# A change to a kernel

A Trainium2 kernel in raw Bass. Each change is traced through the code before it is run; then its result is given, and at the end why.

## The inputs

From the reference program:

~~~python
kernel_name = 'mk_seq_preln_d1_jaxref_r4_95ad8f'
~~~

The reference program's inputs, by name, type and shape:

~~~text
L0_attn_hidden_states: float32 [1, 2048, 512]
L0_attn_Wq: float32 [512, 512]
L0_attn_Wk: float32 [512, 512]
L0_attn_Wv: float32 [512, 512]
L0_attn_Wb: float32 [512, 8]
L0_attn_conv_q: float32 [512, 4]
L0_attn_conv_k: float32 [512, 4]
L0_attn_conv_v: float32 [512, 4]
L0_attn_norm_w: float32 [64]
L0_attn_Wo: float32 [512, 512]
L0_ffn_gate_w: float32 [16, 512]
L0_ffn_expert_up_w: float32 [16, 704, 512]
L0_ffn_expert_down_w: float32 [16, 512, 352]
L0_ffn_shared_up_w: float32 [1408, 512]
L0_ffn_shared_down_w: float32 [512, 704]
~~~

## The kernel

This version passes the check below. Parts that the changes do not touch are left out, as marked.

~~~python
from contextlib import ExitStack
import concourse.bass as bass
from concourse import mybir
F32 = mybir.dt.float32
I32 = mybir.dt.int32
ALU = mybir.AluOpType
ACT = mybir.ActivationFunctionType
AX = mybir.AxisListType
P = 128
T, D = 2048, 512
H, DH = 8, 64
NT = T // P
DC = D // P
HH = H // 2
TAPS = 4
HALO = TAPS - 1
E = 16
# ... lines 18 to 31 left out
HB = C // 2
# ... lines 33 to 43 left out
TPG = GN // P
# ... lines 45 to 77 left out
def local_routing(dve, link, linked, lg, z, sc, rank, sel, mx, sm, gs, grank, gsel, tri, pa, pb, s_z, s_e, s_sel, lo, n, part):
# ... lines 79 to 88 left out
    def ties_of_earlier(m, k):
        b = pb[:, 0:m * k * k].rearrange("p (t e j) -> p t e j", e=k, j=k)
        link(dve.tensor_tensor(b, b, tri[:, 0:k, 0:k].unsqueeze(1).to_broadcast([P, m, k, k]), ALU.mult))
    def count(out, m, k):
        link(dve.tensor_tensor(pa[:, 0:m * k * k], pa[:, 0:m * k * k], pb[:, 0:m * k * k], ALU.add))
# ... lines 94 to 109 left out
    if part == 2:
        linked()
        beats(gs[:, at, :], pa, G, ALU.is_gt)
        beats(gs[:, at, :], pb, G, ALU.is_equal)
# ... lines 114 to 124 left out
    if 4 <= part < 4 + ranks:
        four = slice(lo + TPG * ((part - 4) // 2), lo + TPG * ((part - 4) // 2) + TPG)
        linked()
        if part % 2 == 0:
            beats(sc[:, four, :], pa, E, ALU.is_gt)
            beats(sc[:, four, :], pb, E, ALU.is_equal)
# ... lines 131 to 147 left out
def least(eng, sem, n):
    if n > 0:
        eng.wait_ge(sem, n)
def attention(nc, es, x_d, wq_d, wk_d, wv_d, wb_d, cq_d, ck_d, cv_d, nw_d, wo_d, gw_d, shu_d, shd_d, region, wsh,
# ... lines 152 to 154 left out
    def sem(name):
        return es.enter_context(nc.semaphore(name))
# ... lines 157 to 181 left out
    wb, cw, nw = sb("wb", [P, DC, H]), sb("cw", [P, 3 * DC, TAPS]), sb("nw", [P, 1])
# ... lines 183 to 188 left out
    th, sk, ske, rk, rs, hb, ssq = (sb(n, [P, 2 * H]) for n in ("th", "sk", "ske", "rk", "rs", "hb", "ssq"))
    sqk = [sb(f"sqk{i}", [P, 2 * H]) for i in range(2)]
    ng = [sb(f"ng{i}", [P, 2 * H]) for i in range(4)]
    qe = [sb(f"qe{i}", [P, 2 * H]) for i in range(4)]
    vh = [sb(f"vh{i}", [P, D]) for i in range(VH_RING)]
    NP = [sb(f"NP{i}", [P, H * C]) for i in range(NP_RING)]
    TT = [sb(f"TT{i}", [P, H * C]) for i in range(TT_RING)]
    PT = [sb(f"PT{i}", [P, H * C]) for i in range(2)]
    LX, LT = route["keep"][:, 0:HB * HB], route["keep"][:, HB * HB:2 * HB * HB]
    xg, sa, ssg = sh["xg"], sh["sa"], sh["ssg"]
    s_wup, s_wdn, s_xgl, s_sgp, s_sup, s_ssg, s_sa, s_sdn, s_sacc = (sh[n] for n in (
        "w_up", "w_down", "xg_loaded", "gate_psum", "up_psum", "silu", "gated", "down_psum", "added"))
    pa, pb, zc = sb("prod_a", [P, 1024]), sb("prod_b", [P, 1024]), sb("zc", [P, 256])
    Wt = sb("Wt", [P, H * HB])
    Rs, Us, S = sb("Rs", [P, D]), sb("Us", [P, D]), sb("S", [P, HH * DH])
    osb, osq = [sb(f"osb{i}", [P, D]) for i in range(2)], sb("osq", [P, D])
    so, ro = sb("so", [P, H]), sb("ro", [P, H])
    oT = sb("oT", [P, DC, P])
    x2r, x2n = [sb(f"x2r{i}", [P, D]) for i in range(2)], [sb(f"x2n{i}", [P, D]) for i in range(2)]
    st2, mv2, r2, nm2 = sb("st2", [P, 6]), sb("mv2", [P, 2]), sb("r2", [P, 1]), sb("nm2", [P, 1])
    x2g = sb("x2g", [P, DC, P])
    nd_d = dram("gram_blocks", (NT, 4 * H, HB * HB))
    vd_d, td_d = dram("inverse_turned", (DC, P, HB * HB)), dram("inverse_rows", (DC, P, HB * HB))
    def bank(name, n=1):
        return es.enter_context(nc.psum_tensor(name, [P, n, D], F32))
    pProj, pS, pT0, pT1, pG, pC = bank("pProj"), bank("pS"), bank("pT0"), bank("pT1"), bank("pG", 2), bank("pC", 2)
    s_xl, s_no, s_la, s_x2l, s_x2s, s_xns, s_shl, s_shs = ([sem(f"{n}{i}") for i in range(2)] for n in (
# ... lines 216 to 224 stand in the diff
     s_x2Tp, s_x2g, s_lgp, s_lg, s_QS, s_hb, s_ske, s_ng, c_dve, c_pool, c_conv) = (sem(n) for n in (
         "ln1_stats", "ln1_rstd", "xn_ready", "xnT_psum", "xnT_ready", "beta_psum", "tanh_done", "proj_psum", "raw_ready",
         "halo_ready", "conv_done", "silu_done", "k_tok_psum", "k_tok_ready", "k_squared", "k_sums",
         "q_tok_psum", "q_squared", "q_sums", "v_tok_psum", "v_ready", "coefs", "q_coefs", "gram_psum", "gram_scaled",
         "P_psum", "P_ready", "inverse_done", "W_psum", "W_ready", "X_psum", "X_ready", "TT_scaled",
         "R_psum", "R_ready", "U_psum", "U_ready", "O_psum", "O_ready", "S_psum", "S_ready", "o_squared", "o_sums",
         "on_ready", "oT_psum", "oT_ready", "y_psum", "x2_ready", "ln2_stats", "ln2_rstd", "x2n_ready",
         "x2nT_psum", "x2nT_ready", "logit_psum", "logits_ready", "QS_psum", "beta_halves", "k_sums_eps", "ng_ready", "dve_chain", "pool_chain", "conv_chain"))
    def pair_ok(p):
        return 0 <= p < PAIRS
    def opening(u, s):
        return SLOTS * (u + 6) + s
    def place(p, i):
        if p >= 2:
            return 3 * DC * p + i
        return DC * p + i if i < DC else 2 * DC * (p + 1) + i - DC
    def chunk(n):
        if n >= 6 * DC:
            return divmod(n, 3 * DC)
        if n < 2 * DC:
            return divmod(n, DC)
        p, i = divmod(n - 2 * DC, 2 * DC)
        return p, i + DC
    EARLY = 9 * DC
    INVERT = 21
    ROUTE_AT, ROUTE_PARTS = (NT - TPG + 2, 2), 5 + 2 * (NG - 1)
    def tile_ok(t):
        return 0 <= t < NT
# ... lines 253 to 271 left out
    def heads_of(ap, t, w=DH):
        one = ap[:, H * (t % 2):H * (t % 2) + H]
# ... lines 274 to 279 left out
        whole = buf[:, :] if len(buf.shape) == 2 else buf
        return bass.AP(whole.tensor, whole.offset + off, [list(whole.ap[0])] + [list(d) for d in dims])
    with nc.Block() as block:
        @block.sync
        def _(sp):
            xv = x_d.rearrange("b (t p) d -> (b t) p d", p=P)
            av, nv = acc_d.rearrange("(t p) d -> t p d", p=P), x2n_d.rearrange("(t p) d -> t p d", p=P)
            ov = out.rearrange("b (t p) d -> (b t) p d", p=P)
            rows = xs_d.rearrange("(q p) (c n) -> q p c n", p=P, c=DC)
            zeroed = [0]
            def load_x(t):
                least(sp, s_xTp, t - 1)
                sp.dma_start(xin[t % 2][:, :], xv[t]).then_inc(s_xl[t % 2], 16)
            def store_gram(t):
                sp.wait_ge(s_N, t + 1)
                for b in range(4):
                    lane = nd_d[t][H * b:H * b + H, :].rearrange("g (i k) -> i g k", k=HB)
                    sp.dma_start(lane, block_rows(NP[t % NP_RING], b)[:, :, HB * (b % 2):HB * (b % 2) + HB])\
                        .then_inc(s_no[t % 2], 16)
            def load_lanes(t):
                b = t // 4
                sp.wait_ge(s_no[t % 2], 64 * (t // 2 + 1))
                least(sp, s_I, b - 1)
# ... lines 303 to 310 stand in the diff
                    lanes = slice(4 * H * (t % 4) + H * b, 4 * H * (t % 4) + H * b + H)
                    at = slice(HB * (b % 2), HB * (b % 2) + HB)
                    sp.dma_start(block_rows(TT[t % TT_RING], b)[:, :, at],
                                 vd_d[t // 4][lanes, :].rearrange("g (j i) -> j g i", i=HB)).then_inc(s_tt[t % TT_RING], 16)
                    if b % 2 == 0:
                        sp.dma_start(block_rows(NP[t % NP_RING], b)[:, :, 0:HB],
                                     td_d[t // 4][lanes, :].rearrange("g (i k) -> i g k", k=HB))\
                            .then_inc(s_tt[t % TT_RING], 16)
            def load_shared_up(i):
                cols_ = slice(0, 5 * P) if i == 0 else slice(5 * P, UPCOLS)
                sp.dma_start(wsh["up"][:, :, cols_], shu_d.rearrange("(c p) n -> p c n", p=P)[:, :, cols_]).then_inc(s_wup[i], 16)
            def load_shared_down():
                for i in range(2):
                    sp.dma_start(wsh["down"][EDGE * i:EDGE * i + EDGE, 0, :], shd_d[0:EDGE, :]).then_inc(s_wdn, 16)
                sp.dma_start(wsh["down"][:, 1:UNITS, :], shd_d[EDGE:SI, :].rearrange("(c p) n -> p c n", p=P)).then_inc(s_wdn, 16)
            def load_group(gr):
                sp.wait_ge(s_xts, 16 * TPG * (gr + 1))
                for i in range(TPG):
                    sp.dma_start(xg[gr % 2][:, :, P * i:P * i + P],
                                 xT_d[TPG * gr + i].rearrange("p (c n) -> p c n", c=DC)).then_inc(s_xgl[gr % 2], 16)
            def load_sums(j):
                sp.wait_ge(s_x2s[j % 2], 16 * (j // 2 + 1))
                sp.dma_start(sq[j % 2][:, :], av[j]).then_inc(s_shl[j % 2], 16)
            def zero_rows():
                if zeroed[0] < NQ:
                    sp.dma_start(rows[zeroed[0]], zeros[:, :].unsqueeze(1).to_broadcast([P, DC, RW // DC])).then_inc(s_zeroed, 16)
# ... lines 337 to 339 left out
            order = ((1, wk_d), (2, wv_d), (0, wq_d))
            sp.dma_start(w3[:, 1], wk_d.rearrange("(c p) n -> p c n", p=P)).then_inc(s_w3[1], 16)
            sp.dma_start(wb[:, :, :], wb_d.rearrange("(c p) n -> p c n", p=P)).then_inc(s_wload, 16)
            for i, w in enumerate((cq_d, ck_d, cv_d)):
                sp.dma_start(cw[:, DC * i:DC * i + DC, :], w.rearrange("(c p) n -> p c n", p=P)).then_inc(s_wload, 16)
            for i, w in order[1:]:
                sp.dma_start(w3[:, i], w.rearrange("(c p) n -> p c n", p=P)).then_inc(s_w3[i], 16)
            for i in range(2):
                sp.dma_start(nw[DH * i:DH * i + DH, :], nw_d.rearrange("(p o) -> p o", o=1)).then_inc(s_wo, 16)
            sp.dma_start(wo[:, :, :], wo_d.rearrange("(c p) n -> p c n", p=P)).then_inc(s_wo, 16)
            sp.dma_start(gw[:, :, :], gw_d.rearrange("(c p) n -> p c n", p=P)).then_inc(s_wo, 16)
            sp.wait_ge(s_const, 5)
            sp.wait_ge(s_init, TT_RING)
            for u in range(FIRST, LAST):
                even = u % 2 == 0
                for s in range(SLOTS):
                    if s == 0:
                        p = (u + 8) // 2
                        if even and pair_ok(p) and p > 0:
                            load_x(2 * p)
                            load_x(2 * p + 1)
                        if tile_ok(u - 2):
# ... lines 362 to 384 stand in the diff
                        v = u - 2
                        sp.wait_ge(s_x2n, v + 1)
                        sp.dma_start(nv[v], x2n[v % 2][:, :]).then_inc(s_xns[v % 2], 16)
                        sp.wait_ge(s_x2g, v + 1)
                        sp.dma_start(xT_d[v], x2g[:, :, :]).then_inc(s_xts, 16)
                    if s == 3 and tile_ok(u):
                        least(sp, s_x2n, u - 1)
                        least(sp, s_x2s[u % 2], 16 * (u // 2))
                        sp.dma_start(x2r[u % 2][:, :], xv[u]).then_inc(s_x2l[u % 2], 16)
# ... lines 394 to 405 stand in the diff
                        load_shared_up(0)
                    if u == 11 and s == 0:
                        sp.wait_ge(s_silu, 3 * DC * PAIRS)
                        load_group(0)
                    if u == 12 and s == 0:
                        load_shared_up(1)
                    if u == 13 and s == 0:
                        load_shared_down()
                        load_group(1)
                    if u == 12 and s == 0:
                        sp.wait_ge(s_kss, NT)
                        sp.wait_ge(s_qss, NT)
                        for j in range(2):
                            load_sums(j)
                    for j in range(EARLY_TILES):
                        if fill_slot(u, s) == event_slot(down_end(j)) + 1:
                            sp.wait_ge(s_sacc, j + 1)
                            sp.dma_start(ov[j], sq[j % 2][:, :]).then_inc(s_shs[j % 2], 16)
# ... lines 424 to 430 stand in the diff
                sp.wait_ge(s_x2s[par], 16 * NT // 2)
                sp.wait_ge(s_xns[par], 16 * NT // 2)
                sp.wait_ge(s_shs[par], 16 * EARLY_TILES // 2)
                sp.wait_ge(s_xgl[par], 16 * TPG)
            sp.wait_ge(s_xts, 16 * NT)
            sp.wait_ge(s_zeroed, 16 * NQ)
        @block.gpsimd
        def _(pool):
            links = [0]
            def link(ins):
                ins.then_inc(c_pool, 1)
                links[0] += 1
                pool.wait_ge(c_pool, links[0])
            pool.memset(ident[:, :], 0.0).then_inc(s_const, 1)
            pool.memset(causal[:, :], 1.0).then_inc(s_const, 1)
            pool.memset(zeros[:, :], 0.0).then_inc(s_const, 1)
            pool.memset(nhalf[:, :], -0.5).then_inc(s_zero, 1)
            pool.memset(raw[:, :, 0:HALO], 0.0).then_inc(s_halo, 3)
            pool.wait_ge(s_const, 3)
            pool.affine_select(out=ident[:, :], in_=ident[:, :], compare_op=ALU.not_equal, fill=1.0,
                               base=0, pattern=[[-1, P]], channel_multiplier=1).then_inc(s_const, 1)
            for c in range(2):
                link(pool.affine_select(out=causal[cols(c, C), :], in_=causal[cols(c, C), :], compare_op=ALU.is_ge, fill=0.0,
                                        base=0, pattern=[[1, C]], channel_multiplier=-1))
            pool.memset(nhalf[:, :], -0.5).then_inc(s_const, 1)
            pool.memset(route["tri"][:, :, :], 1.0).then_inc(s_zero, 1)
            pool.wait_ge(s_zero, 2)
            pool.affine_select(out=route["tri"][:, :, :], in_=route["tri"][:, :, :], compare_op=ALU.is_gt, fill=0.0,
                               base=0, pattern=[[1, E], [-1, E]], channel_multiplier=0).then_inc(s_zero, 1)
            pool.wait_ge(s_const, 5)
# ... lines 461 to 490 left out
            def o_norm(t):
# ... lines 492 to 495 left out
                link(pool.tensor_tensor(ro[:, :], ro[:, :], qe[t // 2 % 4][:, H * (t % 2):H * (t % 2) + H], ALU.add))
                link(pool.tensor_tensor(ro[:, :], ro[:, :], nhalf[:, 0:H], ALU.pow))
                o = by_head(osb[t % 2][:, :])
                pool.tensor_tensor(o, o, ro[:, :].unsqueeze(2).to_broadcast([P, H, DH]), ALU.mult).then_inc(s_on, 1)
# ... lines 500 to 506 left out
            for u in range(FIRST, LAST):
                even = u % 2 == 0
                for s in range(SLOTS):
                    if s == 0:
                        if tile_ok(u):
                            scale_inverse(u)
                        if tile_ok(u - 2):
                            rstd2(u - 2)
                        if not even and pair_ok((u + 7) // 2) and u != -5:
                            rstd1((u + 7) // 2)
                    if s == 1 and tile_ok(u - 1):
# ... lines 518 to 528 left out
                    if s == 0 and not even and pair_ok((u + 5) // 2) and u != -3:
                        beta_halves((u + 5) // 2)
                    if s == 2 and not even and pair_ok((u + 5) // 2) and u != -3:
                        k_lengths((u + 5) // 2)
                    if s == 2 and even and pair_ok((u + 6) // 2) and u + 6 > 2:
                        halo((u + 6) // 2, 2)
                    if s == 4 and even and pair_ok((u + 4) // 2) and u != -4:
                        q_coefs((u + 4) // 2)
                    if s == 5 and not even and pair_ok((u + 7) // 2) and u + 7 > 2:
# ... lines 538 to 540 left out
        def _(act):
# ... lines 542 to 552 left out
            def tanh(p):
                act.wait_ge(s_bp, p + 1)
                least(act, s_hb, p)
                act.activation(th[:, :], pT0[:, 0, 0:2 * H], ACT.Tanh, scale=0.5).then_inc(s_th, 1)
# ... lines 557 to 590 left out
            def w_copy(t):
                act.wait_ge(s_Wp, t + 1)
                least(act, s_Xp, t)
                for c in range(2):
                    r = slice(C * c, C * c + HB)
                    act.activation(Wt[r, :], pT1[r, 0, 0:H * HB], ACT.Copy).then_inc(s_W, 1)
            def x_copy(t):
                act.wait_ge(s_Xp, t + 1)
                for c in range(2):
                    r = slice(C * c, C * c + HB)
                    act.activation(TT[t % TT_RING][r, :].rearrange("p (g n) -> p g n", n=C)[:, :, HB:C],
                                   pT1[r, 0, 0:H * HB].rearrange("p (g n) -> p g n", n=HB), ACT.Copy).then_inc(s_X, 1)
# ... lines 603 to 629 left out
            def x2T_copy(t):
                act.wait_ge(s_x2Tp, t + 1)
                least(act, s_lgp, t)
                least(act, s_xts, 16 * t)
# ... lines 634 to 645 left out
            act.wait_ge(s_wload, 4 * 16)
            act.wait_ge(s_S0, 1)
            for u in range(FIRST, LAST):
                even = u % 2 == 0
                pk = (u + 6) // 2
                old = (u + 4) // 2
                new = (u + 7) // 2
                for s in range(SLOTS):
                    if tile_ok(u) and s in (2, 5):
                        s_copy(u, s // 3)
                        o_copy(u, s // 3)
                    if even and pair_ok(pk):
                        raw_copy(3 * DC * pk + s)
                    if not even and pair_ok((u + 5) // 2):
                        raw_copy(3 * DC * ((u + 5) // 2) + SLOTS + s)
                    if tile_ok(u) and s in (1, 4):
                        u_copy(u, s // 3)
                    if tile_ok(u) and s == 0:
                        x_copy(u)
                    if even and s == 0 and pair_ok(pk) and pk != 1:
# ... lines 666 to 676 left out
                    if even and s == 1 and pair_ok(old):
                        silu(3 * DC * old + 10)
                        silu(3 * DC * old + 11)
                    if even and s in (3, 5) and pair_ok(pk):
                        for g in range(2):
                            silu(3 * DC * pk + s - 3 + g)
                    if not even and s in (1, 3, 5) and pair_ok((u + 5) // 2):
                        for g in range(2):
                            silu(3 * DC * ((u + 5) // 2) + 3 + s + g)
                    if even and s in (2, 3) and pair_ok(old) and old > 0:
                        q_squares(2 * old + s - 2)
                    if not even and pair_ok((u + 5) // 2) and s in (0, 1) and u != -3:
                        k_rows(u + 5 + s)
                    if not even and pair_ok(new) and new != 1:
# ... lines 691 to 694 left out
                    if s == 0 and tile_ok(u - 1):
                        o_square(u - 1)
                    if s == 1 and tile_ok(u - 2):
                        make_x2n(u - 2)
                    if s == 2 and tile_ok(u - 2):
                        x2T_copy(u - 2)
                    if s == 3 and tile_ok(u - 1):
                        oT_copy(u - 1)
                    if s == 5 and tile_ok(u + 1):
# ... lines 704 to 710 left out
        def _(pe):
# ... lines 712 to 727 left out
            def betas(p):
                pe.wait_ge(s_xnT, 2 * p + 2)
                if p == 0:
                    pe.wait_ge(s_wload, 4 * 16)
                if p == 1:
                    pe.wait_ge(s_ksq, 2)
                for h in range(2):
                    for k in range(DC):
                        mm = pe.matmul(pT0[:, 0, H * h:H * h + H], xnT[p % 2][:, k, cols(h, P)], wb[:, k, :],
# ... lines 737 to 782 left out
            def gram(t, u):
                p = t // 2
                least(pe, s_N, t)
                if t % 2 == 0:
                    least(pe, s_PT, capped(u + 2))
                for n in range(HH):
                    for c in range(2):
                        for f in range(2):
                            kk = kq[p % KQ_RING][half(f), n, tok(t, c)]
                            mm = pe.matmul(pG[cols(c, C), f, cols(n)], kk, kk, start=True, stop=True)
                mm.then_inc(s_G, 1)
# ... lines 794 to 802 left out
            def merge_w(t):
                pe.wait_ge(s_tt[t % TT_RING], 96 * (t // TT_RING + 1))
                least(pe, s_x2, t - 1)
                for g in range(H):
# ... lines 807 to 811 left out
            def merge_x(t):
                pe.wait_ge(s_W, 2 * t + 2)
                for g in range(H):
# ... lines 815 to 865 left out
            def out_proj(t):
                pe.wait_ge(s_oT, t + 1)
                if t == 0:
                    pe.wait_ge(s_wos, DC)
# ... lines 870 to 922 left out
            def shared_down_edge(j):
                gr, i = divmod(j, TPG)
                rows = slice(EDGE * (j % 2), EDGE * (j % 2) + EDGE)
                if i == 0:
                    pe.wait_ge(s_edge, gr + 1)
# ... lines 928 to 952 left out
            pe.wait_ge(s_const, 5)
            pe.wait_ge(s_S0, 1)
# ... lines 955 to 957 left out
            mm.then_inc(s_zS, 1)
            for u in range(FIRST, LAST):
                even = u % 2 == 0
                pk = (u + 6) // 2
                pq = (u + 5) // 2
                old = (u + 4) // 2
                new = (u + 7) // 2
                for s in range(SLOTS):
                    if tile_ok(u) and s in (0, 3):
                        hop_r(u, s // 3)
                    if tile_ok(u) and s in (2, 5):
                        hop_o(u, s // 3)
                    if s == 1 and tile_ok(u + 1):
                        scores(u + 1)
                    if even and pair_ok(pk):
                        project(3 * DC * pk + s)
                    if not even and pair_ok(pq):
                        project(3 * DC * pq + SLOTS + s)
                    if tile_ok(u) and s in (1, 4):
# ... lines 977 to 981 left out
                    if opening(u, s) in (10, 11):
                        kT(opening(u, s) - 8)
                    if opening(u, s) in (9, 11, 13, 15):
                        gram((opening(u, s) - 9) // 2, u)
                    if opening(u, s) in (14, 15):
                        vT_turn(opening(u, s) - 14)
                    if opening(u, s) in (18, 19):
                        qT(opening(u, s) - 18)
                    if s == 0:
                        if tile_ok(u):
                            merge_x(u)
                        if even and pair_ok(pk) and pk != 1:
                            betas(pk)
                        if not even and pair_ok(pq) and pq != 1:
                            kT(2 * pq)
                    if s == 1:
                        if not even and pair_ok(pq) and pq != 1:
                            kT(2 * pq + 1)
                        if tile_ok(u - 3):
                            gate(u - 3)
                    if s == 2:
                        if tile_ok(u - 2):
# ... lines 1004 to 1016 stand in the diff
                        if tile_ok(u - 1):
                            out_proj(u - 1)
                        if even and pair_ok(old) and old > 0:
# ... lines 1020 to 1032 stand in the diff
        @block.vector
        def _(dve):
            links, convs = [0], [0]
            def link(ins):
                ins.then_inc(c_dve, 1)
                links[0] += 1
            def linked():
                dve.wait_ge(c_dve, links[0])
            def ln1_stats(p):
                least(dve, s_r1, p)
                for i in range(2):
                    dve.wait_ge(s_xl[i], 16 * (p + 1))
                    link(dve.bn_stats(st1[:, i, :], xin[i][:, :]))
                linked()
                for i in range(2):
                    dve.bn_aggr(mv1[:, i, :], st1[:, i, :]).then_inc(s_st1, 1)
            def conv(g):
                dve.wait_ge(s_raw, 2 * (g + 2))
                for j in range(TAPS - 1):
                    if j:
                        dve.wait_ge(c_conv, convs[0])
                    for h in range(2):
                        i = chunk(g + h)[1]
# ... lines 1056 to 1064 left out
            def k_sums(t):
                dve.wait_ge(s_ksq, t + 1)
                least(dve, s_ske, t // 2)
                dve.tensor_reduce(sk[:, cols(t % 2, H)], by_head(sq[t % 2][:, :]), AX.X, ALU.add).then_inc(s_kss, 1)
# ... lines 1069 to 1079 left out
            def q_sums(t):
                dve.wait_ge(s_qsq, t + 1)
                least(dve, s_qe, t // 2)
                dve.tensor_reduce(ssq[:, cols(t % 2, H)], by_head(sq[t % 2][:, :]), AX.X, ALU.add).then_inc(s_qss, 1)
            def make_v(t):
# ... lines 1085 to 1087 left out
                dve.tensor_tensor(by_head(vh[t % VH_RING][:, :]), by_head(pT0[:, 0, :]),
                                  sqk[t // 2 % 2][:, cols(t % 2, H)].unsqueeze(2).to_broadcast([P, H, DH]), ALU.mult)\
                   .then_inc(s_vh, 1)
            def scale_gram(t):
                dve.wait_ge(s_G, t + 1)
                dve.wait_ge(s_ng, t // 2 + 1)
                least(dve, s_Xp, t - NP_RING + 1)
                dve.tensor_tensor(half_major(NP[t % NP_RING][:, :]), two_banks(pG), heads_of(ng[t // 2 % 4], t), ALU.mult)\
                   .then_inc(s_N, 1)
# ... lines 1097 to 1125 left out
            def seed(b, i):
                M = LA[b % 2]
                if i == 1:
                    link(dve.tensor_copy(grid(LX, 1, (264, 4)), grid(M, 32, (264, 4))))
# ... lines 1130 to 1132 left out
                link(dve.tensor_tensor(prod, grid(M, 32 * i, (264, 4), (0, i), (1, i)),
                                       grid(LX, 0, (264, 4), (32, i), (1, i)), ALU.mult))
                linked()
                link(dve.tensor_reduce(grid(LX, i, (264, 4), (32, i)), prod, AX.X, ALU.add))
            def turn_blocks():
                linked()
                link(dve.tensor_copy(grid(LT, 0, (264, 4), (32, 8), (1, 8)), grid(LX, 0, (264, 4), (1, 8), (32, 8))))
            def eight_z(b, m):
                M, r = LA[b % 2], 16 * m * 33
                link(dve.tensor_tensor(grid(pa, 512 * m, (64, 8), (8, 8), (1, 8)), grid(M, r + 8 * 32, (0, 8), (32, 8), (1, 8)),
                                       grid(LX, r, (32, 8), (0, 8), (1, 8)), ALU.mult))
            def eight_t(m):
                r = 16 * m * 33 + 8 * 33
                link(dve.tensor_tensor(grid(pa, 512 * m, (64, 8), (8, 8), (1, 8)), grid(LT, r, (32, 8), (0, 8), (1, 8)),
# ... lines 1147 to 1150 left out
            def eight_rows(m):
                r = 16 * m * 33 + 8 * 32
                link(dve.tensor_reduce(grid(LT, r, (32, 8), (1, 8)), grid(pa, 512 * m, (64, 8), (8, 8), (1, 8)), AX.X, ALU.add))
            def turn_eight(m):
                r = 16 * m * 33
                link(dve.tensor_copy(grid(LX, r + 8, (32, 8), (1, 8)), grid(LT, r + 8 * 32, (1, 8), (32, 8))))
            Z_PARTS = ((0, 4, 0, 16), (4, 4, 4, 12), (8, 8, 8, 8))
            T_PARTS = ((0, 8, 8), (8, 4, 12), (12, 4, 16))
            def z_mult(b, part, buf):
                c, n, lo, w = Z_PARTS[part]
                link(dve.tensor_tensor(grid(buf, 0, (16 * w, n), (w, 16), (1, w)),
                                       grid(LA[b % 2], 16 * 32 + lo, (0, n), (32, 16), (1, w)),
                                       grid(LX, 32 * c + lo, (32, n), (0, 16), (1, w)), ALU.mult))
            def z_sum(part, buf):
                c, n, lo, w = Z_PARTS[part]
                link(dve.tensor_reduce(grid(zc, 16 * c, (1, 16 * n)), grid(buf, 0, (w, 16 * n), (1, w)), AX.X, ALU.add))
            def t_mult(part, buf):
                i, n, w = T_PARTS[part]
                link(dve.tensor_tensor(grid(buf, 0, (16 * w, n), (w, 16), (1, w)),
                                       grid(LT, (16 + i) * 32 + 16, (32, n), (0, 16), (1, w)),
                                       grid(zc, 0, (0, n), (16, 16), (1, w)), ALU.mult))
            def t_sum(part, buf):
                i, n, w = T_PARTS[part]
                link(dve.tensor_reduce(grid(LT, (16 + i) * 32, (32, n), (1, 16)),
                                       grid(buf, 0, (16 * w, n), (w, 16), (1, w)), AX.X, ALU.add))
# ... lines 1176 to 1181 stand in the diff
                if part == 1:
# ... lines 1183 to 1192 stand in the diff
                    eight_t(0)
                    eight_t(1)
                    linked()
                    eight_rows(0)
                    eight_rows(1)
# ... lines 1198 to 1225 stand in the diff
                    dve.tensor_copy(grid(LX, 16, (32, 16), (1, 16)), grid(LT, 16 * 32, (1, 16), (32, 16))).then_inc(s_I, 1)
            def shared_gated(n):
                c = n % UNITS
                if c == 0:
                    least(dve, s_sdn, TPG * (n // UNITS))
                if n == 0:
                    dve.wait_ge(s_vtp, NT)
                    dve.wait_ge(s_silu, 3 * DC * PAIRS)
                dve.wait_ge(s_ssg, n + 1)
                if c:
                    dve.wait_ge(s_sup, ups_until(n))
                    dve.tensor_tensor(sa[:, c, :], ssg[n % 2][:, :], pT0[:, 0, :], ALU.mult).then_inc(s_sa, 1)
                else:
                    dve.wait_ge(s_sgp, n + 1)
                    dve.tensor_tensor(edge_cols(sa[0:EDGE, 0, :], 0), edge_cols(ssg[n % 2][0:EDGE, :], 0),
                                      edge_cols(pT0[EDGE:P, 0, :], 0), ALU.mult).then_inc(s_edge, 1)
                    dve.tensor_tensor(edge_cols(sa[EDGE:P, 0, :], 1), edge_cols(ssg[n % 2][0:EDGE, :], 1),
                                      edge_cols(pT0[EDGE:P, 0, :], 1), ALU.mult).then_inc(s_sa, 1)
            def shared_sums(j):
                dve.wait_ge(s_shl[j % 2], 16 * (j // 2 + 1))
                dve.wait_ge(s_sdn, j + 1)
                dve.tensor_tensor(sq[j % 2][:, :], sq[j % 2][:, :], (pProj, pT0)[j % 2][:, 0, :], ALU.add).then_inc(s_sacc, 1)
# ... lines 1248 to 1253 stand in the diff
                              route["sm"], route["gs"], route["grank"], route["gsel"], route["tri"], pa, pb,
                              route["s_z"], route["s_e"], route["s_sel"], 0, NT - TPG, part)
            dve.memset(S[:, :], 0.0).then_inc(s_S0, 1)
            link(dve.memset(LX[:, :], 0.0))
            link(dve.memset(LT[:, :], 0.0))
            linked()
            link(dve.memset(grid(LX, 0, (33, HB)), 1.0))
            link(dve.memset(grid(LT, 0, (33, HB)), 1.0))
            linked()
            for i in range(TT_RING):
                dve.memset(TT[i][:, :], 0.0).then_inc(s_init, 1)
            dve.wait_ge(s_wload, 4 * 16)
            dve.wait_ge(s_const, 5)
            for u in range(FIRST, LAST):
                even = u % 2 == 0
                pk = (u + 6) // 2
                pq = (u + 5) // 2
                old = (u + 4) // 2
                g0 = 3 * DC * (pk if even else pq)
                for s in range(SLOTS):
                    if s in (0, 3) and tile_ok(u):
# ... lines 1275 to 1282 stand in the diff
                        if s == 5 and old > 0:
                            make_v(2 * old)
                    if not even and s == 0 and pair_ok((u + 3) // 2) and u + 3 > 0:
                        make_v(2 * ((u + 3) // 2) + 1)
                    if opening(u, s) == 0:
                        ln1_stats(1)
                    if opening(u, s) in (11, 12):
                        k_sums(opening(u, s) - 9)
                        if opening(u, s) == 12:
                            coefs(1)
                    if opening(u, s) in (14, 16):
                        scale_gram((opening(u, s) - 10) // 2)
                    if opening(u, s) in (14, 15):
                        make_v(opening(u, s) - 14)
                    if opening(u, s) in (19, 20):
                        q_sums(opening(u, s) - 19)
                    if s == 1 and tile_ok(u - 1):
                        o_sums(u - 1)
                    if s == 2 and tile_ok(u + 1):
                        mask_scores(u + 1)
                    if even and pair_ok(pk) and s in (2, 4):
                        conv(g0 + s - 2)
                    if not even and pair_ok(pq):
                        if s in (1, 2) and pq != 1:
# ... lines 1307 to 1314 stand in the diff
                        logits(u - 3)
                    if s == 5 and tile_ok(u - 1):
                        make_x2(u - 1)
                    if s == 5 and even and pair_ok(pk + 1) and pk + 1 != 1:
# ... lines 1319 to 1328 stand in the diff
                    for j in range(EARLY_TILES):
                        if fill_slot(u, s) == event_slot(down_end(j)):
                            shared_sums(j)
                    part = SLOTS * (u - ROUTE_AT[0]) + s - ROUTE_AT[1]
                    if 0 <= part < ROUTE_PARTS:
                        route_local(part)
                    if u == -1 and s == 1:
                        dve.wait_ge(s_wo, 4 * 16)
                        for c in range(DC):
                            dve.tensor_scalar(wo[:, c, :], wo[:, c, :], nw[:, 0:1], None, ALU.mult).then_inc(s_wos, 1)
NE = E + 2
NQ = K * T // P + E - 1
assert NQ % 2 == 1
NS = 3
def routing(nc, es, counts, scratch, lg, xall, pos, qslot, qexp, tiles_to, s_pos, s_read, s_routed, route, s_xall):
    def sb(name, shape, dt=F32):
        return es.enter_context(nc.sbuf_tensor(name, shape, dt))
    used = [0]
    def part(*shape):
        size = 1
        for n in shape:
            size *= n
# ... lines 1351 to 1355 left out
    pa, pb = both[:, 0:TPG * E * E], both[:, TPG * E * E:]
    cmp_ = part(NT, E)
    before, ones = part(P), part(P)
# ... lines 1359 to 1388 left out
    def route_dve(dve):
# ... lines 1390 to 1399 left out
        for step in range(7):
            local_routing(dve, mark, marked, lg, route["z"], sc, rank, sel, route["mx"], route["sm"], route["gs"],
                          route["grank"], route["gsel"], route["tri"], pa, pb, route["s_z"], route["s_e"], s_sel,
# ... lines 1403 to 1445 left out
def experts(nc, es, wup_d, wdn_d, xs_d, acc_d, x2n_d, xT_d, lg, pos, qslot, qexp, tiles_to, wsh, route, sh, out):
# ... lines 1447 to 1451 left out
    def sem(name):
        return es.enter_context(nc.semaphore(name))
# ... lines 1454 to 1471 left out
    s_w, s_accl, s_id = sem("weights_loaded"), sem("acc_loaded"), sem("ident_ready")
    s_xall, s_ups, s_edge = sem("x2n_loaded"), sem("up_copied"), sem("edge_even2")
    s_xgl, s_sgp, s_sup, s_ssg, s_sa, s_sdn, s_sacc = (sh[n] for n in (
        "xg_loaded", "gate_psum", "up_psum", "silu", "gated", "down_psum", "added"))
    s_scat = [sem(f"rows_scattered{i}") for i in range(2)]
    s_xl, s_ml = [sem(f"slots_loaded{i}") for i in range(2)], [sem(f"slot_meta{i}") for i in range(2)]
    s_add, s_ex, s_base = sem("rows_added"), sem("meta_taken"), sem("base_stored")
    s_xT, s_gp, s_g, s_up, s_a, s_aT, s_yp, s_y = (sem(n) for n in (
# ... lines 1480 to 1502 left out
    s_pos, s_read, s_routed = sem("pos_ready"), sem("counts_read"), sem("routed")
    route_act, route_pool, route_pe, route_dve = routing(nc, es, pD[0], w[:, 2], lg, xall, pos, qslot, qexp, tiles_to,
                                                         s_pos, s_read, s_routed, route, s_xall)
    with nc.Block() as block:
# ... lines 1507 to 1627 left out
        def _(dve):
            def gated(n):
# ... lines 1630 to 1634 left out
                else:
                    dve.wait_ge(s_sdn, TPG * (n // UNITS))
                    dve.wait_ge(s_sgp, n + 1)
                    dve.tensor_tensor(edge_cols(sa[0:EDGE, 0, :], 0), edge_cols(ssg[n % 2][0:EDGE, :], 0),
                                      edge_cols(pU[n % 2][EDGE:P, :], 0), ALU.mult).then_inc(s_edge, 1)
# ... lines 1640 to 1691 left out
        def _(pe):
# ... lines 1693 to 1708 left out
            def down(j):
                gr, i = divmod(j, TPG)
                if i == 0:
                    if gr > 1:
                        pe.wait_ge(s_edge, gr - 1)
# ... lines 1714 to 1764 left out
def program(nc, x, wq, wk, wv, wb, cq, ck, cv, nw, wo, gw, wup, wdn, shu, shd, out):
    with ExitStack() as es:
# ... lines 1767 to 1775 left out
        keep = es.enter_context(nc.sbuf_tensor("route_keep", [P, 2 * HB * HB], F32))
        def sem(name):
            return es.enter_context(nc.semaphore(name))
        sh = {"xg": [region[:, XG_AT + DC * GN * i:XG_AT + DC * GN * (i + 1)].rearrange("p (c n) -> p c n", c=DC)
# ... lines 1780 to 1782 left out
              "w_up": [sem(f"shared_up_w{i}") for i in range(2)], "w_down": sem("shared_down_w"),
              "xg_loaded": [sem(f"xg_loaded{i}") for i in range(2)], "gate_psum": sem("shared_gate_psum"),
              "up_psum": sem("shared_up_psum"), "silu": sem("shared_silu"), "gated": sem("shared_gated"),
              "down_psum": sem("shared_down_psum"), "added": sem("shared_added")}
        route = {"keep": keep, "s_z": sem("z_ready"), "s_e": sem("exp_done"), "s_sel": sem("sel_ready")}
# ... lines 1788 to 1794 left out
        route["tri"] = es.enter_context(nc.sbuf_tensor("tri", [P, E, E], F32))
# ... lines 1796 to 1831 left out
~~~

## The check

Each version is built for the chip and then run in the instruction-level simulator with its race detector on. The run must end, and the outputs must be finite and agree with the reference within bounds. A version can fail by a data race, a semaphore race, a deadlock, NaN or inf, wrong values, a read of memory that it has not written, or a refusal by the build. The simulator fills memory that was never written with NaN and refuses most reads of bytes that still belong to an earlier tile. The race detector takes semaphore waits and drains, with what follows from them, as order. Queue order serves between TensorE's matmuls and transposes, except in the row-tile case below; on another engine it does not order a compute instruction's write after an earlier compute instruction's read, whatever the distance. It also counts as data races, when nothing orders them, two engines on one PSUM bank and 32-partition quadrant, reads included; two matmuls from different row tiles of one tiling mode into one bank and quadrant; and two Pool instructions in which different Q7 cores both read or both write the same 16 partitions, the cores being counted from each operand's start partition. A wait on an engine's compute instruction covers its earlier compute instructions. Most reads of SBUF or PSUM bytes last written under another tensor's name are refused, padding included.

## Change 1, to the kernel above

~~~diff
--- before.py
+++ after.py
@@ -216,9 +216,9 @@
         "x_loaded", "gram_stored", "gram_lanes", "x_again", "x2_stored", "x2n_stored", "shared_x2_loaded", "shared_stored"))
     s_tt = [sem(f"inverse_loaded{i}") for i in range(TT_RING)]
     s_w3 = [sem(f"proj_w_loaded{i}") for i in range(3)]
-    (s_wload, s_wo, s_const, s_zero, s_init, s_S0, s_zS, s_wos, s_zeroed, s_vo, s_xts, s_edge) = (sem(n) for n in (
+    (s_wload, s_wo, s_const, s_zero, s_init, s_S0, s_zS, s_wos, s_zeroed, s_vf, s_vo, s_xts, s_edge) = (sem(n) for n in (
         "w_loaded", "wo_loaded", "consts", "zeros_ready", "tables_ready", "S_started", "S_psum_zero", "wo_scaled",
-        "slots_zeroed", "inverse_stored", "x2nT_stored", "edge_even"))
+        "slots_zeroed", "inverse_first_stored", "inverse_stored", "x2nT_stored", "edge_even"))
     (s_st1, s_r1, s_xn, s_xTp, s_xnT, s_bp, s_th, s_proj, s_raw, s_halo, s_conv, s_silu, s_ktp, s_ktc, s_ksq, s_kss,
      s_qtp, s_qsq, s_qss, s_vtp, s_vh, s_coef, s_qe, s_G, s_N, s_Pp, s_PT, s_I, s_Wp, s_W, s_Xp, s_X, s_TT,
      s_Rp, s_R, s_Up, s_U, s_Op, s_O, s_Sp, s_S, s_osq, s_so, s_on, s_oTp, s_oT, s_yp, s_x2, s_st2, s_r2, s_x2n,
@@ -303,8 +303,11 @@
                 sp.dma_start(LA[b % 2][4 * H * (t % 4):4 * H * (t % 4) + 4 * H, :], nd_d[t]).then_inc(s_la[b % 2], 16)
             def store_inverse(b):
                 sp.wait_ge(s_I, b + 1)
-                sp.dma_start(vd_d[b], LX[:, :]).then_inc(s_vo, 16)
-                sp.dma_start(td_d[b], LT[:, :]).then_inc(s_vo, 16)
+                sp.dma_start(vd_d[b][0:4 * H, :], LX[0:4 * H, :]).then_inc(s_vf, 16)
+                sp.dma_start(td_d[b][0:4 * H, :], LT[0:4 * H, :]).then_inc(s_vf, 16)
+            def store_others(b):
+                sp.dma_start(vd_d[b][4 * H:P, :], LX[4 * H:P, :]).then_inc(s_vo, 16)
+                sp.dma_start(td_d[b][4 * H:P, :], LT[4 * H:P, :]).then_inc(s_vo, 16)
             def load_inverse(t):
                 least(sp, s_Up, 2 * (t - TT_RING) + 2)
                 for b in range(4):
@@ -362,23 +365,24 @@
                             v = u - 2
                             sp.wait_ge(s_x2, v + 1)
                             sp.dma_start(av[v], x2r[v % 2][:, :]).then_inc(s_x2s[v % 2], 16)
-                    if s == 0 and even and tile_ok(u + 4) and u + 4 != 2:
-                        load_lanes(u + 4)
-                    if s == 1 and even and tile_ok(u + 5) and u + 5 != 3:
+                    if s == 4 and not even and tile_ok(u + 5) and u + 5 != 2:
                         store_gram(u + 5)
-                    if s == 2 and even and tile_ok(u + 5) and u + 5 != 3:
+                    if s == 5 and not even and tile_ok(u + 6) and u + 6 != 3:
                         load_lanes(u + 5)
-                    if s == 5 and not even and tile_ok(u + 5) and u + 5 != 2:
-                        store_gram(u + 5)
+                        store_gram(u + 6)
+                    if s == 0 and even and tile_ok(u + 5) and u + 5 != 3:
+                        load_lanes(u + 5)
                     if opening(u, s) in (15, 17):
                         store_gram((opening(u, s) - 11) // 2)
                     if opening(u, s) in (16, 18):
                         load_lanes((opening(u, s) - 12) // 2)
                     if opening(u, s) == INVERT + 8:
                         store_inverse(0)
-                        sp.wait_ge(s_vo, 32)
+                        sp.wait_ge(s_vf, 32)
                         load_inverse(0)
                     if opening(u, s) == INVERT + 9:
+                        store_others(0)
+                        sp.wait_ge(s_vo, 32)
                         for t in range(1, 4):
                             load_inverse(t)
                     if s == 2 and tile_ok(u - 2):
@@ -394,12 +398,14 @@
                     if s >= 4 and u % 4 == 3 and tile_ok(u + 1) and u + 1 > 0:
                         if s == 4:
                             store_inverse((u + 1) // 4)
-                            sp.wait_ge(s_vo, 32 * ((u + 1) // 4 + 1))
+                            sp.wait_ge(s_vf, 32 * ((u + 1) // 4 + 1))
                             load_inverse(u + 1)
                         else:
+                            store_others((u + 1) // 4)
+                            sp.wait_ge(s_vo, 32 * ((u + 1) // 4 + 1))
                             for t in range(u + 2, u + 5):
                                 load_inverse(t)
-                    if u == 10 and s == 1:
+                    if u == 10 and s == 3:
                         sp.wait_ge(s_proj, 3 * DC * PAIRS)
                         sp.wait_ge(s_bp, PAIRS)
                         sp.wait_ge(s_xTp, NT)
@@ -424,7 +430,7 @@
                             if j + 2 < EARLY_TILES:
                                 sp.wait_ge(s_shs[j % 2], 16 * (j // 2 + 1))
                                 load_sums(j + 2)
-                    if u >= 0 and not (u % 4 == 3 and s >= 2):
+                    if u >= 0 and not (u % 4 == 3 and s >= 2) and not (u % 4 == 1 and s >= 4) and not (u % 4 == 2 and s < 1):
                         zero_rows()
             assert zeroed[0] == NQ
             for par in range(2):
@@ -1004,13 +1010,13 @@
                             x2T(u - 2)
                         if even and pair_ok(old) and old > 0:
                             qT(2 * old)
+                        if not even and pair_ok(pq) and pq >= 2:
+                            gram(2 * pq, u)
                     if s == 3:
                         if tile_ok(u - 1):
                             oT_turn(u - 1)
                         if even and pair_ok(old) and old > 0:
                             qT(2 * old + 1)
-                        if not even and pair_ok(pq) and pq >= 2:
-                            gram(2 * pq, u)
                         if not even and pair_ok(new) and new != 1:
                             xT(2 * new)
                     if s == 4:
@@ -1020,13 +1026,13 @@
                             vT_turn(2 * old)
                         if not even and pair_ok(new) and new != 1:
                             xT(2 * new + 1)
+                        if not even and pair_ok(pq) and pq >= 2:
+                            gram(2 * pq + 1, u)
                     if s == 5:
                         if tile_ok(u + 1):
                             merge_w(u + 1)
                         if even and pair_ok(old) and old > 0:
                             vT_turn(2 * old + 1)
-                        if not even and pair_ok(pq) and pq >= 2:
-                            gram(2 * pq + 1, u)
                     for piece in range(FILL * fill_slot(u, s), FILL * fill_slot(u, s) + FILL):
                         if 0 <= piece < EARLY_MM:
                             shared_piece(piece)
@@ -1176,6 +1182,7 @@
             def inverse(b, part):
                 if part == 0:
                     dve.wait_ge(s_la[b % 2], 64 * (b // 2 + 1))
+                    least(dve, s_vf, 32 * b)
                     least(dve, s_vo, 32 * b)
                     for i in range(1, 5):
                         seed(b, i)
@@ -1183,10 +1190,10 @@
                     for i in range(5, 8):
                         seed(b, i)
                     turn_blocks()
+                if part == 2:
                     linked()
                     eight_z(b, 0)
                     eight_z(b, 1)
-                if part == 2:
                     eight_sum(zc[:, 0:128])
                 if part == 3:
                     linked()
@@ -1198,28 +1205,29 @@
                     linked()
                     turn_eight(0)
                     turn_eight(1)
+                if part == 4:
                     linked()
                     z_mult(b, 0, pa)
-                if part == 4:
                     z_mult(b, 1, pb)
+                if part == 5:
                     linked()
                     z_sum(0, pa)
-                if part == 5:
+                    z_sum(1, pb)
                     linked()
                     z_mult(b, 2, pa)
-                    z_sum(1, pb)
+                if part == 6:
                     linked()
                     z_sum(2, pa)
                     linked()
                     t_mult(0, pa)
-                if part == 6:
                     t_mult(1, pb)
+                if part == 7:
                     linked()
                     t_sum(0, pa)
-                if part == 7:
+                    t_sum(1, pb)
+                if part == 8:
                     linked()
                     t_mult(2, pa)
-                    t_sum(1, pb)
                     linked()
                     t_sum(2, pa)
                     linked()
@@ -1248,6 +1256,7 @@
             def route_local(part):
                 if part == 0:
                     dve.wait_ge(s_zero, 3)
+                    dve.wait_ge(s_vf, 32 * (NT // 4))
                     dve.wait_ge(s_vo, 32 * (NT // 4))
                     dve.wait_ge(s_lg, NT - TPG)
                 local_routing(dve, link, linked, lg, route["z"], route["sc"], route["rank"], route["sel"], route["mx"],
@@ -1275,8 +1284,6 @@
                         residual(u, s // 3)
                     if even and pair_ok(old):
                         if s == 0:
-                            if old != 1:
-                                scale_gram(2 * old + 1)
                             conv(3 * DC * old + 10)
                         if s in (3, 4) and old > 0:
                             q_sums(2 * old + s - 3)
@@ -1307,8 +1314,8 @@
                             k_sums(2 * pq + s - 1)
                             if s == 2:
                                 coefs(pq)
-                        if s == 4 and pq != 1:
-                            scale_gram(2 * pq)
+                        if s in (3, 5) and pq > 1:
+                            scale_gram(2 * pq + s // 4)
                         if s in (0, 2, 4):
                             conv(g0 + 4 + s)
                     if s == 1 and tile_ok(u - 3):
@@ -1319,10 +1326,12 @@
                         ln1_stats(pk + 1)
                     if INVERT <= opening(u, s) < INVERT + 8:
                         inverse(0, opening(u, s) - INVERT)
-                    if u % 4 == 2 and s >= 2 and 0 < (u + 2) // 4 < NT // 4:
-                        inverse((u + 2) // 4, s - 2)
+                        if opening(u, s) == INVERT + 7:
+                            inverse(0, 8)
+                    if u % 4 == 2 and s >= 1 and 0 < (u + 2) // 4 < NT // 4:
+                        inverse((u + 2) // 4, s - 1)
                     if u % 4 == 3 and s < 4 and 0 < (u + 1) // 4 < NT // 4:
-                        inverse((u + 1) // 4, 4 + s)
+                        inverse((u + 1) // 4, 5 + s)
                     for n in range(EARLY_UNITS):
                         if fill_slot(u, s) == event_slot(up_end(n)):
                             shared_gated(n)
~~~

### Trace

1. The hunks in order.
- Names: adds semaphore `s_vf` ("inverse_first_stored"), with 12 further names shifted consistently.
- SP `store_inverse`: rows 0:4H of LX and LT go on `s_vf`. `store_others` stores rows 4H:P on `s_vo`.
- SP order: `store_gram`/`load_lanes` move to odd u s=4 and s=5 and to even u s=0. `store_others` is added at INVERT+9 and at s=5 of u%4==3. The u==10 block moves from s=1 to s=3. `zero_rows` is skipped in more slots.
- PE: `gram(2*pq)` moves from s=3 to s=2 and `gram(2*pq+1)` from s=5 to s=4 (bank pair pG).
- DVE `inverse`: nine parts instead of eight, over buffers pa, pb, zc, LX and LT, and part 0 also waits on `s_vf`.
- `route_local`: waits on `s_vf`.
- DVE loop: `scale_gram(2*old+1)` is removed from even u. The odd-u call becomes s in (3,5) with `pq > 1`. The inverse calls are renumbered.

2. Semaphore names. The tuple gains `s_vf` between `s_zeroed` and `s_vo`, and the string goes between "slots_zeroed" and "inverse_stored". Position and order agree.

3. Inverse stores. `store_inverse(b)` adds 2 x 16 = 32 on `s_vf` per b, and its wait is 32*(b+1). `store_others(b)` adds 32 on `s_vo`, with the same wait. Does `load_inverse(4b)` read only stored lanes? For t%4==0 the lanes are 4H*0+H*b.., at most 32 rows, so 0:32. Those are the rows covered by `s_vf`. Tiles t%4 = 1..3 read rows 32:128, after `s_vo`. The Trainium skill (DMA page) says the full increment means the data has landed, and each batch is waited on in full before the next, so no two batches share a count.

4. LX/LT reuse. `inverse(b,0)` waits for `s_vf` and `s_vo` at 32*b. SP reaches both stores of b-1 at u=4b-5 and u=4b-1 style slots, before batch b begins at u%4==2. That ordering closes.

5. Lanes on SP. Odd u=-5: s=4 gives `store_gram(0)`, and s=5 has u+6=1, so `load_lanes(0)` and `store_gram(1)`. Even u=-4, s=0: `load_lanes(1)`. For u=-3 the values 2 and 3 are excluded and served by opening slots 15..18: `store_gram(2)`, `load_lanes(2)`, `store_gram(3)`, `load_lanes(3)`. A middle trip, u=3: `store_gram(8)`, `load_lanes(8)`, `store_gram(9)`, then `load_lanes(9)` at u=4. The last is u=9: 14, 14, 15, then 15 at u=10. Each tile occurs once on SP.

6. Gram on PE. Opening slots 9, 11, 13 and 15 give `gram(0)`, `gram(1)`, `gram(2)` and `gram(3)`. The loop calls require `pq >= 2`: u=-1, pq=2 gives tiles 4 and 5, and u=9, pq=7 gives 14 and 15. All 16 tiles occur once. Each starts with `least(pe, s_N, t)`, so tile t needs t scalings already done.

7. Scaling on DVE: do all 16 tiles still occur? The calls left are these two:
`if opening(u, s) in (14, 16): scale_gram((opening(u, s) - 10) // 2)`, which gives (14-10)//2 = 2 and (16-10)//2 = 3;
`if s in (3, 5) and pq > 1: scale_gram(2 * pq + s // 4)`, where 3//4 = 0 and 5//4 = 1. For u=-1, pq=2 this gives 4 and 5. For u=9, pq=7 it gives 14 and 15.
Tiles 0 and 1 are in neither list.

8. Where tiles 0 and 1 were before. The old odd call was `s == 4 and pq != 1`: at u=-5, pq=(−5+5)//2=0, so `scale_gram(0)` ran at opening 6*1+4=10. The old even call ran when `old != 1`: at u=-4, old=0, so `scale_gram(1)` ran at opening 12. The even call is removed, and the new guard `pq > 1` rejects pq=0 as well as pq=1. Could u=-5 be covered by another printed call? All remaining lines of the DVE slot loop are printed in the kernel or the hunks, and no third `scale_gram` appears.

9. Consequence on PE. `gram(0)` at opening 9 needs `s_N` >= 0, which `least` skips, and raises `s_G` to 1. `gram(1)` at opening 11 executes `pe.wait_ge(s_N, 1)`. The printed increment of `s_N` is in `scale_gram` alone. DVE's first call is `scale_gram(2)` at opening 14, which starts with `dve.wait_ge(s_G, 3)`. `s_G` reaches 3 only after `gram(1)` and `gram(2)`, which stand behind PE's wait. PE waits for DVE and DVE waits for PE.

10. SP agrees. `store_gram(0)` at u=-5, s=4 executes `sp.wait_ge(s_N, 1)` and never passes, so later loads stop too. Even if DVE blocked on another earlier wait behind the stalled PE, nothing could raise `s_N`. The cycle does not depend on timing.

11. The inverse parts. Part 1 ends in `turn_blocks`, which links its copy. Part 2 starts with `linked()`, then `eight_z`, then `eight_sum`, whose body is left out. Part 4 multiplies into pa and pb, and part 5 has `linked()` before the sums and again before pa is rewritten. In part 6, `z_sum(2, pa)` is followed by `linked()` before `t_mult(0, pa)`, while pb was read by `z_sum(1, pb)` two waits earlier. Part 7 waits and sums both. Part 8 waits, then `t_mult(2, pa)`. Every reuse has a wait. Part 8 of batch 0 is run at INVERT+7, and later batches use parts 0..4 at s=1..5 and 5..8 at s=0..3, nine in total. These run only after the stalled point.

12. Could a race come first? Up to opening 11 the moved lines that have run are SP's `store_gram(0)`, which only waits, and no moved compute. PE's gram moves begin at u=-1. Nothing changed before the stall makes a new unordered access.

13. Forecast: the missing scalings of tiles 0 and 1 should leave PE on `s_N >= 1`, SP on `s_N >= 1` and DVE on `s_G >= 3`, on every schedule. The stores and inverse hunks hold as printed but are not reached. The run is expected to hang.

Verdict before the run: it deadlocks (chance of passing: 2 in 100).

### Result

The version deadlocked.

~~~text
DeadlockException: Deadlock detected!
simulate(): machine quiescent with 41 timeline(s) still parked — deadlock:
  Core 0: PE waits for DVE, DVE waits for PE.
  The program has branches, so an instruction said to be still to come may never run.
  Core 0: PE is stuck at I
~~~

## Trying a fix

Steps 7 to 9 found this fault: the message's "PE waits for DVE, DVE waits for PE" is `gram(1)` on `s_N` >= 1 against `scale_gram(2)` on `s_G` >= 3. A repair can supply scalings 0 and 1 in their former places, openings 10 and 12.

~~~diff
--- before.py
+++ after.py
@@ -1285,4 +1285,6 @@
                     if even and pair_ok(old):
                         if s == 0:
+                            if old == 0:
+                                scale_gram(1)
                             conv(3 * DC * old + 10)
                         if s in (3, 4) and old > 0:
@@ -1298,5 +1300,5 @@
                         if opening(u, s) == 12:
                             coefs(1)
-                    if opening(u, s) in (14, 16):
+                    if opening(u, s) in (10, 14, 16):
                         scale_gram((opening(u, s) - 10) // 2)
                     if opening(u, s) in (14, 15):
~~~

Opening 10 gives `scale_gram(0)` and u=-4, s=0 gives `scale_gram(1)`, so the counts reach PE's `gram(1)` and `gram(2)` in time, and all 16 tiles are scaled once, in order. Both calls keep their former order against `conv`, `k_sums` and `coefs`. The remaining risk is a fault in the moved stores or the nine inverse parts, which the hang hid; the printed waits there close, but `eight_sum` is left out. Chance of passing: 87 in 100.

The patched version passed the check.

The pass confirms that scaling tiles 0 and 1 removes the hang; the patched version was not run on a chip. The patch cures the fault and gives up no part of the change. In the try's cause, "is `gram(1)`" against `scale_gram(2)` is an inference: the message names the two engines, and its printed part shows neither engine's wait. SP still reaches `store_gram(1)` at opening 11, before its scaling at opening 12; this can hold later SP loads. No run tested the other hunks alone.

## Why change 1 failed

The deciding rule comes from the code: a wait needs an increment that some engine issues, and `scale_gram` alone raises `s_N`. Before the change, the old odd call and the old even call served the prologue as well as the loop, so each early gram had its scaling one slot behind it. A chip would hang too (not run); the Trainium skill's page on debugging hangs lists unsatisfiable semaphore waits as a cause.

The trace in hindsight. The forecast was right, for the real cause; steps 7 to 9 decided it.

Three side statements are false. Step 1, "12 further names shifted": only `s_vo`, `s_xts` and `s_edge` follow the insertion, so 3. Step 4, "at u=4b-5 and u=4b-1 style slots": the looped stores of batch b-1 are both at u = 4b-5, s = 4 and 5; batch 0 uses openings 29 and 30. Step 11, "two waits earlier": three `linked()` calls lie between `z_sum(1, pb)` and `t_mult(1, pb)`.

The first result does not settle DVE's exact stop and did not reach the inverse and looped store hunks. The patched version ran to the end with them in place and passed the check.

To carry over. When calls in a software pipeline are moved and their guards rewritten, list the tile indices of every remaining call, prologue included, and check that each tile a later semaphore wait counts on is still produced exactly once.
